# A change to a kernel

A Trainium2 kernel in Tile. Each change is traced through the code before it is run; then its result is given, and at the end why.

## The inputs

From the reference program:

~~~python
kernel_name = 'mk_decoder_preln_d1_seqx_r4_af1ab0'
~~~

The reference program's inputs, by name, type and shape:

~~~text
x: float32 [2, 512, 1024]
ctx_4096: float32 [2, 1024, 1024]
L0_attn_w_qkv: float32 [1536, 1024]
L0_attn_b_qkv: float32 [1536]
L0_attn_w_o: float32 [1024, 1024]
L0_attn_b_o: float32 [1024]
L0_xattn_x1_scale: float32 [1]
L0_xattn_x1_zp: float32 [1]
L0_xattn_x2_scale: float32 [1]
L0_xattn_x2_zp: float32 [1]
L0_ffn_W_org: float32 [1024, 1024]
L0_ffn_lora_down: float32 [8, 1024, 64]
L0_ffn_lora_up: float32 [8, 64, 1024]
L0_ffn_lora_keys: float32 [8, 128]
L0_ffn_Wq: float32 [128, 1024]
~~~

## The kernel

This version passes the check below.

~~~python
import math
from contextlib import ExitStack
import concourse.bass as bass
import concourse.tile as tile
from concourse import mybir
from concourse.masks import make_identity
from concourse._compat import with_exitstack
F32 = mybir.dt.float32
BF16 = mybir.dt.bfloat16
AF = mybir.ActivationFunctionType
ALU = mybir.AluOpType
AX = mybir.AxisListType
P = 128
B, S, D = 2, 512, 1024
NH, NKV, HD = 32, 8, 32
CTX = 1024
E, R = 8, 64
KD = 128
NT = S // P
NK = D // P
NC = NH * HD // P
KV = NKV * HD
EPS = 1e-5
QMIN, QMAX = 0.0, 255.0
ROUND = 1.5 * 2.0**23
MASKED = -1e20
BIG = 3.0e38
HALF = 128.0
IN_ORDER = {
    getattr(mybir.EngineType, n) for n in ('PE', 'DVE', 'Activation', 'Pool')
}
RING = 12
SLOT_S = (1.8, 2.3, 2.9, 3.4)
SLOT_T = (2.2, 0.6, 0.4, 0.1)
SIDE = (3.4, 2.6, 1.9, 1.7)
FILL_1 = 124.0
FILL_2 = 172.0
@with_exitstack
def kernel_body(
    ctx: ExitStack,
    tc: tile.TileContext,
    x: bass.AP,
    cx: bass.AP,
    wqT: bass.AP,
    wkvT: bass.AP,
    bqk: bass.AP,
    bv: bass.AP,
    woT: bass.AP,
    bo: bass.AP,
    qp: bass.AP,
    worgT: bass.AP,
    down: bass.AP,
    up: bass.AP,
    keysT: bass.AP,
    wqfT: bass.AP,
    cos: bass.AP,
    sin: bass.AP,
    out: bass.AP,
):
    nc = tc.nc
    ctx.enter_context(tc.manual_schedule(engines=IN_ORDER))
    stack = ctx.enter_context(ExitStack())
    pool = lambda name, bufs, on=stack, **kw: on.enter_context(tc.tile_pool(name=name, bufs=bufs, **kw))
    PSUM = bass.MemoryType.PSUM
    const = pool("const", 1)
    ring = pool("ring", RING)
    act = pool("act", 3)
    xres = pool("xres", 1)
    xnp = pool("xn", 2)
    small = pool("small", 2)
    ps_mm = pool("ps_mm", 3, space=PSUM)
    attn = ExitStack()
    kvp = pool("kv", 2, attn)
    qtp = pool("qt", 8, attn)
    rope = pool("rope", 2, attn)
    ptp = pool("pt", 1, attn)
    msp = pool("ms", 3, attn)
    ps_sc = pool("ps_sc", 1, attn, space=PSUM)
    ps_pv = pool("ps_pv", 1, attn, space=PSUM)
    def constant(shape, name, dtype=F32):
        return const.tile(shape, dtype, tag=name, name=name)
    def load_x(dst, i):
        nc.sync.dma_start(dst, x[i * P : (i + 1) * P, :])
    xt = [xres.tile([P, D], F32, tag=f"x{t}", name=f"x0_{t}") for t in range(NT)]
    load_x(xt[0], 0)
    ident = constant([P, P], "ident")
    make_identity(nc, ident)
    identb = constant([P, P], "identb", BF16)
    nc.vector.tensor_copy(identb, ident)
    ones = constant([P, P], "ones")
    nc.gpsimd.memset(ones, 1.0)
    onesb = constant([P, P], "onesb", BF16)
    nc.gpsimd.memset(onesb, 1.0)
    power = constant([P, 1], "power")
    nc.gpsimd.memset(power, -0.5)
    mask = constant([P, S], "mask", BF16)
    nc.gpsimd.memset(mask, 0.0)
    nc.gpsimd.affine_select(
        out=mask[:, S - P :],
        in_=mask[:, S - P :],
        compare_op=ALU.is_ge,
        fill=MASKED,
        base=0,
        pattern=[[-1, P]],
        channel_multiplier=1,
    )
    spread = constant([P, P], "spread", BF16)
    nc.gpsimd.memset(spread, 1.0)
    for sign, base in ((1, -3), (-1, 5)):
        nc.gpsimd.affine_select(
            out=spread,
            in_=spread,
            compare_op=ALU.is_ge,
            fill=0.0,
            base=base,
            pattern=[[-32 * sign, 4], [0, 32]],
            channel_multiplier=sign,
        )
    terms = []
    for i in range(2):
        m = constant([P, NT, 4, 32], f"terms{i}", BF16)
        nc.gpsimd.memset(m, 0.0)
        terms.append(m)
    def load_tiles(src, name, cols, per, width):
        rows = src.shape[0]
        tiles = []
        for j in range(rows // P // per):
            w = ring.tile([P, per, width], F32, tag="w", name=f"{name}{j}")
            nc.sync.dma_start(
                w, src[j * per * P : (j + 1) * per * P, cols].rearrange("(c p) n -> p c n", p=P)
            )
            tiles.append(w)
        return lambda k: tiles[k // per][:, k % per, :]
    def load_rows(src, name):
        n = src.shape[1]
        return load_tiles(src, name, slice(0, n), 1024 // n, n)
    turn = [0]
    xn_done = []
    def evacuate(dst, src):
        turn[0] += 1
        if turn[0] % 2 or not xn_done:
            nc.scalar.copy(dst, src)
        else:
            nc.vector.tensor_copy(dst, src)
    def moments(src, name):
        st = small.tile([P, 2, 6], F32, tag="bnst", name=f"st_{name}")
        for h in range(2):
            nc.vector.bn_stats(st[:, h, :], src[:, h * 512 : (h + 1) * 512])
        mv = small.tile([P, 2], F32, tag="mv", name=f"mv_{name}")
        nc.vector.bn_aggr(mv, st.rearrange("p a b -> p (a b)"))
        rstd = small.tile([P, 1], F32, tag="rstd", name=f"rstd_{name}")
        nc.vector.tensor_scalar(rstd, mv[:, 1:2], EPS, None, ALU.add)
        nc.gpsimd.tensor_tensor(rstd, rstd, power, ALU.pow)
        return mv[:, 0:1], rstd
    def normal(dst, src, mean, rstd):
        nc.vector.tensor_scalar(dst, src, mean, rstd, ALU.subtract, ALU.mult)
    def transpose_f32(dst, t, src, name):
        for g in range(NK // 4):
            ps = ps_mm.tile([P, 4, P], F32, tag="mm", name=f"tr_{name}_{g}")
            for j in range(4):
                k = 4 * g + j
                nc.tensor.transpose(ps[:, j, :], src[:, k * P : (k + 1) * P], ident)
                yield 0.11
            evacuate(dst[:, 4 * g : 4 * g + 4, t * P : (t + 1) * P], ps)
    done = set()
    queue = []
    credit = [0.0]
    at = [0]
    def step():
        key, gen = queue[0]
        try:
            us = next(gen)
            credit[0] -= us
        except StopIteration:
            queue.pop(0)
            if key[0] != "q" and key[0] != "k":
                done.add(key)
    def may_start():
        key = queue[0][0]
        if key == ("post", 0):
            return at[0] > NC
        return key[0] != "q" or key[1] < at[0] + NC - 1
    def fill(us):
        credit[0] += us
        while queue and credit[0] > 0 and may_start():
            step()
    def need(key):
        while key not in done:
            if any(k == key for k, _ in queue):
                step()
            else:
                side_piece()
    soon, side = [], []
    spare = [0.0]
    free = [False]
    def piece(us, fn, key=None, where=side):
        where.append((us, fn, key))
        if free[0]:
            side_work(100.0)
    def side_piece():
        us, fn, key = (soon or side).pop(0)
        fn()
        spare[0] -= us
        if key:
            done.add(key)
    def side_work(us):
        spare[0] = min(spare[0], 1.0) + us
        while (soon or side) and spare[0] > 0:
            side_piece()
    def force(key):
        while key not in done:
            side_piece()
    swap = [i ^ 1 for i in range(32)]
    xT, kTs, vs, qTs = {}, {}, {}, {}
    def rotate(dst, ps, bias_col, key):
        name = "_".join(map(str, key))
        bias = bqk_sb[:, bias_col : bias_col + 1]
        bias_swapped = bsw_sb[:, bias_col : bias_col + 1]
        def first():
            sh = rope.tile([P, S], F32, tag="sh", name=f"sh_{name}", bufs=1)
            nc.vector.stream_shuffle(sh, ps, swap)
            nc.vector.scalar_tensor_tensor(sh, sh, bias_swapped, sin_sb, ALU.add, ALU.mult)
            def second():
                nc.vector.scalar_tensor_tensor(dst, ps, bias, cos_sb, ALU.add, ALU.mult)
                nc.vector.tensor_tensor(dst, dst, sh, ALU.add)
            soon.insert(0, (1.5, second, key))
        piece(1.5, first, None, soon)
    def g_project(dst, b, w, bias_col, key):
        ps = ps_mm.tile([P, S], F32, tag="mm", name="pj_" + "_".join(map(str, key)))
        for k in range(NK):
            nc.tensor.matmul(ps, w(k), xT[b][:, k, :], start=(k == 0), stop=(k == NK - 1))
            yield 0.86
        rotate(dst, ps, bias_col, key)
    def g_k(b):
        kTs[b] = kvp.tile([P, 2, S], F32, tag="kT", name=f"kT{b}")
        for c in range(2):
            yield from g_project(kTs[b][:, c, :], b, wk[c], NC + c, ("k", b, c))
    def g_q(b, c):
        qTs[b, c] = qtp.tile([P, S], F32, tag="qT", name=f"qT{b}_{c}")
        yield from g_project(qTs[b, c], b, wq[c], c, ("q", b * NC + c))
    def g_v(b, tiles=range(NT)):
        if b not in vs:
            vs[b] = kvp.tile([P, NT, KV], F32, tag="v", name=f"v{b}")
        for t in tiles:
            ps = ps_mm.tile([P, KV], F32, tag="mm", name=f"v_{b}_{t}")
            for k in range(NK):
                nc.tensor.matmul(
                    ps, xT[b][:, k, t * P : (t + 1) * P], wv(k), start=(k == 0), stop=(k == NK - 1)
                )
                yield 0.43
            nc.vector.tensor_tensor(vs[b][:, t, :], ps, bv_sb, ALU.add)
    wv = load_tiles(wkvT, "wv", slice(KV, 2 * KV), 4, KV)
    for t in range(1, NT):
        load_x(xt[t], t)
    bv_sb = constant([P, KV], "bv_sb")
    nc.sync.dma_start(bv_sb, bv.broadcast_to([P, KV]))
    wk = [load_tiles(wkvT, f"wk{c}_", slice(c * P, (c + 1) * P), NK, P) for c in range(2)]
    bqk_sb = constant([P, NC + 2], "bqk_sb")
    nc.sync.dma_start(bqk_sb, bqk)
    cos_sb = constant([P, S], "cos_sb")
    nc.sync.dma_start(cos_sb, cos)
    sin_sb = constant([P, S], "sin_sb")
    nc.sync.dma_start(sin_sb, sin)
    wq = [load_tiles(wqT, f"wq{c}_", slice(c * P, (c + 1) * P), NK, P) for c in range(2)]
    x1_raw = act.tile([P, NT, D], F32, tag="act", name="x1_raw")
    for t in range(NT):
        load_x(x1_raw[:, t, :], NT + t)
    wq += [load_tiles(wqT, f"wq{c}_", slice(c * P, (c + 1) * P), NK, P) for c in range(2, NC)]
    qp_sb = constant([P, 4], "qp_sb")
    nc.sync.dma_start(qp_sb, qp.broadcast_to([P, 4]))
    keys_sb = constant([P, E], "keys_sb")
    nc.sync.dma_start(keys_sb, keysT)
    def load_bo(name):
        t = xnp.tile([P, D], F32, tag="xn", name=name)
        nc.scalar.dma_start(t, bo.broadcast_to([P, D]))
        return t
    def run(gen):
        for _ in gen:
            pass
    xT[0] = act.tile([P, NK, S], F32, tag="act", name="xT0")
    xn0 = []
    def norm_x0(t):
        xn0.append(xnp.tile([P, D], F32, tag="xn", name=f"xn_a{t}"))
        normal(xn0[t], xt[t], *moments(xt[t], f"a{t}"))
    norm_x0(0)
    norm_x0(1)
    for t in range(NT):
        run(transpose_f32(xT[0], t, xn0[t], f"a{t}"))
        if t + 2 < NT:
            norm_x0(t + 2)
        run(g_v(0, [t]))
    xn_done.append(True)
    bsw_sb = constant([P, NC + 2], "bsw_sb")
    nc.vector.stream_shuffle(bsw_sb, bqk_sb, swap)
    bo_sb = load_bo("bo0")
    def norm_x1(t):
        mean, rstd = moments(x1_raw[:, t, :], f"a{NT + t}")
        normal(x1_raw[:, t, :], x1_raw[:, t, :], mean, rstd)
    for c in range(2):
        kTs[0] = kTs[0] if c else kvp.tile([P, 2, S], F32, tag="kT", name="kT0")
        run(g_project(kTs[0][:, c, :], 0, wk[c], NC + c, ("k", 0, c)))
        side_work(10.0)
        norm_x1(c)
        nc.gpsimd.tensor_tensor(xt[c], xt[c], bo_sb, ALU.add)
    for c in range(2):
        run(g_q(0, c))
        side_work(10.0)
        norm_x1(2 + c)
        nc.gpsimd.tensor_tensor(xt[2 + c], xt[2 + c], bo_sb, ALU.add)
    inv_s = constant([P, 2], "inv_s")
    nc.vector.reciprocal(inv_s[:, 0:1], qp_sb[:, 0:1])
    nc.vector.reciprocal(inv_s[:, 1:2], qp_sb[:, 2:3])
    z_off = constant([P, 2], "z_off")
    for w in range(2):
        nc.vector.tensor_scalar(
            z_off[:, w : w + 1], qp_sb[:, 2 * w + 1 : 2 * w + 2], -1.0, HALF, ALU.mult, ALU.add
        )
    s12 = constant([P, 1], "s12")
    nc.vector.tensor_tensor(s12, qp_sb[:, 0:1], qp_sb[:, 2:3], ALU.mult)
    zs = constant([P, 2], "zs")
    nc.vector.tensor_scalar(zs, z_off, s12, None, ALU.mult)
    zz = constant([P, 1], "zz")
    nc.vector.tensor_scalar(zz, z_off[:, 0:1], zs[:, 1:2], float(CTX), ALU.mult, ALU.mult)
    def g_x1():
        xT[1] = act.tile([P, NK, S], F32, tag="act", name="xT1")
        for t in range(NT):
            yield from transpose_f32(xT[1], t, x1_raw[:, t, :], f"a{NT + t}")
    scale = 1.0 / math.sqrt(HD)
    stats, mT, invs, pts, pvs, oT = {}, {}, {}, {}, {}, {}
    def row(s):
        return slice(32 * s, 32 * s + 32)
    def scores(g, t):
        b, c = divmod(g, NC)
        klen = (t + 1) * P
        if g not in stats:
            stats[g] = small.tile([P, NT, 4, 2], F32, tag="stats", name=f"stats{g}")
        sc = ps_sc.tile([P, 4, S], F32, tag="sc", name=f"sc{g}_{t}")
        for s in range(4):
            nc.tensor.matmul(
                sc[:, s, :klen],
                qTs[b, c][row(s), t * P : (t + 1) * P],
                kTs[b][row(s), c // 4, :klen],
                start=True,
                stop=True,
            )
        for s in range(4):
            ms = msp.tile([P, S], F32, tag="ms", name=f"ms{g}_{t}_{s}")
            least = stats[g][:, t, s, 0:1]
            nc.vector.tensor_tensor_reduce(
                out=ms[:, :klen],
                in0=sc[:, s, :klen],
                in1=mask[:, S - klen :],
                scale=-scale,
                scalar=BIG,
                op0=ALU.add,
                op1=ALU.min,
                accum_out=least,
            )
            nc.scalar.activation(
                ms[:, :klen],
                ms[:, :klen],
                AF.Exp,
                bias=least,
                scale=-1.0,
                accum_out=stats[g][:, t, s, 1:2],
            )
    def split(g):
        st = stats.pop(g)
        nc.vector.reciprocal(st[:, :, :, 1], st[:, :, :, 1])
        nc.gpsimd.tensor_scalar(st[:, :, :, 0], st[:, :, :, 0], 1.0 / scale, None, ALU.mult)
        term = terms[g % 2][:, :, :, 0:6].rearrange("p t s (w i) -> p t s w i", i=3)
        nc.gpsimd.tensor_copy(term[..., 0], st)
        nc.gpsimd.tensor_tensor(st, st, term[..., 0], ALU.subtract)
        nc.gpsimd.tensor_copy(term[..., 1], st)
        nc.gpsimd.tensor_tensor(term[..., 2], st, term[..., 1], ALU.subtract)
    def turn_terms(g):
        ps = ps_mm.tile([P, NT, P], BF16, tag="mm", name=f"tm{g}")
        for t in range(NT):
            nc.tensor.transpose(
                ps[:, t, :], terms[g % 2][:, t, :, :].rearrange("p a b -> p (a b)"), identb
            )
        mT[g] = small.tile([P, S], BF16, tag="mT", name=f"mT{g}")
        nc.scalar.copy(mT[g], ps.rearrange("p a b -> p (a b)"))
    def spread_sums(g):
        invs[g] = ps_mm.tile([P, S], F32, tag="mm", name=f"inv{g}")
        nc.tensor.matmul(invs[g], spread, mT[g], start=True, stop=True)
    def keep_sums(g):
        inv_sb = small.tile([P, S], F32, tag="inv", name=f"inv_sb{g}", bufs=1)
        nc.scalar.copy(inv_sb, invs[g])
        invs[g] = inv_sb
    def weights(g, kb):
        b, c = divmod(g, NC)
        n = S - kb * P
        sc = ps_sc.tile([P, 4, S], F32, tag="sc", name=f"st{g}_{kb}")
        for s in range(4):
            nc.tensor.matmul(
                sc[:, s, :n],
                kTs[b][row(s), c // 4, kb * P : (kb + 1) * P],
                qTs[b, c][row(s), kb * P :],
                start=True,
                stop=False,
            )
        for s in range(4):
            nc.tensor.matmul(
                sc[:, s, :n],
                onesb[32 * s : 32 * s + 3, :],
                mT[g][32 * s : 32 * s + 3, kb * P :],
                start=False,
                stop=True,
            )
        pt = ptp.tile([P, 4, n], F32, tag=f"pt{kb}", name=f"pt{g}_{kb}")
        nc.scalar.activation(pt, sc[:, :, :n], AF.Exp, scale=scale)
        nc.gpsimd.affine_select(
            out=pt[:, :, :P],
            in_=pt[:, :, :P],
            compare_op=ALU.is_ge,
            fill=0.0,
            base=0,
            pattern=[[0, 4], [1, P]],
            channel_multiplier=-1,
        )
        pts[g, kb] = pt
    def attend(g, kb):
        b, c = divmod(g, NC)
        if kb == 0:
            pvs[g] = ps_pv.tile([P, S], F32, tag="pv", name=f"pv{g}")
        pt = pts.pop((g, kb))
        for s in range(4):
            h = 4 * (c // 4) + s
            nc.tensor.matmul(
                pvs[g][row(s), kb * P :],
                vs[b][:, kb, h * HD : (h + 1) * HD],
                pt[:, s, :],
                start=(kb == 0),
                stop=(kb == NT - 1),
            )
        if kb == NT - 1:
            if c == 0:
                oT[b] = act.tile([P, NC, S], F32, tag="act", name=f"oT{b}")
            nc.vector.tensor_tensor(oT[b][:, c, :], pvs.pop(g), invs.pop(g), ALU.mult)
    q1T, x3T, q2, corr, xs, hs = {}, {}, {}, {}, {}, {}
    row_sum = {}
    def load_ctx(b, on, width, dst):
        parts = [(k, c) for k in range(CTX // P) for c in range(0, D, width)]
        raws = {}
        def load(i):
            k, c = parts[i]
            raws[i] = on[0].tile([P, width], F32, tag=on[1], name=f"ctx{b}_{k}_{c}")
            nc.sync.dma_start(raws[i], cx[b][k * P : (k + 1) * P, c : c + width])
        def scaled(i):
            r = raws[i]
            nc.scalar.activation(r, r, AF.Identity, bias=qp_sb[:, 3:4], scale=inv_s[:, 1:2])
        def rounded(i):
            k, c = parts[i]
            if c == 0:
                q2[b, k] = dst(k)
            r = raws.pop(i)
            nc.vector.tensor_scalar(r, r, QMIN, QMAX, ALU.max, ALU.min)
            nc.vector.tensor_scalar(
                q2[b, k][:, c : c + width], r, ROUND, ROUND + HALF, ALU.add, ALU.subtract
            )
        n = len(parts)
        load(0)
        load(1)
        for i in range(n):
            piece(0.8, lambda i=i: scaled(i))
            def turn_over(i=i):
                rounded(i)
                if i + 2 < n:
                    load(i + 2)
            piece(1.4 * width / D + 0.2, turn_over)
    def g_columns(b):
        corr[b] = const.tile([P, D], F32, tag="corr", name=f"corr{b}")
        for h in range(2):
            cols = slice(h * 512, (h + 1) * 512)
            ps = ps_mm.tile([P, 512], F32, tag="mm", name=f"cs{b}_{h}")
            for k in range(CTX // P):
                nc.tensor.matmul(
                    ps, onesb, q2[b, k][:, cols], start=(k == 0), stop=(k == CTX // P - 1)
                )
                yield 0.22
            nc.scalar.activation(corr[b][:, cols], ps, AF.Identity, scale=zs[:, 0:1])
    def g_tokens(b, t, h, terms_, name, how):
        cols = slice(h * 512, (h + 1) * 512)
        ps = ps_mm.tile([P, 512], F32, tag="mm", name=f"{name}{b}_{t}_{h}")
        for k, (l, r) in enumerate(terms_):
            nc.tensor.matmul(
                ps, l[:, t * P : (t + 1) * P], r[:, cols], start=(k == 0), stop=(k == len(terms_) - 1)
            )
            yield 0.22 if how == "ctx" else 0.86
        xh = xs[b][t][:, cols]
        if how == "ctx":
            nc.vector.scalar_tensor_tensor(xh, ps, s12, xh, ALU.mult, ALU.add)
        else:
            nc.vector.tensor_tensor(xh, xh, ps, ALU.add)
    a1 = {}
    def quantize_rows(b, t):
        name = f"b{b}_{t}"
        xi = xs[b][t]
        got = {}
        def begin():
            got["m"] = moments(xi, name)
        def scaled():
            mean, rstd = got["m"]
            nc.vector.tensor_scalar(rstd, rstd, inv_s[:, 0:1], None, ALU.mult)
            off = small.tile([P, 1], F32, tag="off", name=f"off_{name}")
            nc.vector.scalar_tensor_tensor(off, mean, rstd, qp_sb[:, 1:2], ALU.mult, ALU.subtract)
            got["x"] = xnp.tile([P, D], F32, tag="xn", name=f"xn_{name}")
            nc.vector.tensor_scalar(got["x"], xi, rstd, off, ALU.mult, ALU.subtract)
        def rounded():
            xn = got["x"]
            nc.vector.tensor_scalar(xn, xn, QMIN, QMAX, ALU.max, ALU.min)
            a = small.tile([P, D], BF16, tag="a1", name=f"a1_{name}")
            nc.vector.tensor_scalar(a, xn, ROUND, ROUND + HALF, ALU.add, ALU.subtract)
            a1[b, t] = a
            got["t"] = small.tile([P, 1], F32, tag="total", name=f"total_{name}")
            nc.scalar.activation(xn, a, AF.Copy, accum_out=got["t"])
        def corrected():
            total = got["t"]
            nc.vector.tensor_scalar(total, total, zs[:, 1:2], zz, ALU.mult, ALU.add)
            nc.vector.scalar_tensor_tensor(xi, xi, total, corr[b], ALU.add, ALU.add)
        piece(1.9, begin)
        piece(1.5, scaled)
        piece(1.5, rounded, ("a1", b, t))
        piece(1.6, corrected, ("corrected", b, t))
    def g_turn_a(b, t):
        force(("a1", b, t))
        if b not in q1T:
            q1T[b] = act.tile([P, NK, S], BF16, tag="act", name=f"q1T{b}")
        ps = ps_mm.tile([P, NK, P], BF16, tag="mm", name=f"ta{b}_{t}")
        for k in range(NK):
            nc.tensor.transpose(ps[:, k, :], a1[b, t][:, k * P : (k + 1) * P], identb)
            yield 0.06
        evacuate(q1T[b][:, :, t * P : (t + 1) * P], ps)
    x3 = {}
    def norm_rows(b, t):
        got = {}
        def begin():
            got["m"] = moments(xs[b][t], f"c{b}_{t}")
        def end():
            x3[b, t] = xnp.tile([P, D], F32, tag="xn", name=f"xn_c{b}_{t}")
            normal(x3[b, t], xs[b][t], *got["m"])
        piece(1.9, begin)
        piece(1.0, end, ("x3", b, t))
    xsums = {}
    def g_turn_x(b, t):
        force(("x3", b, t))
        if b not in x3T:
            x3T[b] = act.tile([P, NK, S], F32, tag="act", name=f"x3T{b}")
            xsums[b] = small.tile([P, NT, NK], F32, tag="xsums", name=f"xsums{b}")
        yield from transpose_f32(x3T[b], t, x3.pop((b, t)), f"c{b}_{t}")
        nc.vector.tensor_reduce(
            xsums[b][:, t, :], x3T[b][:, :, t * P : (t + 1) * P], AX.X, ALU.add
        )
    coefs = {}
    NE = E * R // P
    kscale = 1.0 / (S * math.sqrt(KD))
    def g_route(b, wqf):
        xsum = small.tile([P, NK], F32, tag="xsum", name=f"xsum{b}")
        nc.vector.tensor_reduce(xsum, xsums[b].rearrange("p t k -> p k t"), AX.X, ALU.add)
        psq = ps_mm.tile([P, 1], F32, tag="mm", name=f"psq{b}")
        for k in range(NK):
            nc.tensor.matmul(
                psq, wqf(k), xsum[:, k : k + 1], start=(k == 0), stop=(k == NK - 1)
            )
            yield 0.25
        qcol = small.tile([P, 1], F32, tag="qcol", name=f"qcol{b}")
        nc.vector.tensor_copy(qcol, psq)
        qrep = small.tile([P, P], F32, tag="a1", name=f"qrep{b}")
        nc.vector.tensor_scalar(qrep, ones, qcol, None, ALU.mult)
        coefs[b] = qrep
    def g_route2(b):
        pss = ps_mm.tile([P, E], F32, tag="mm", name=f"pss{b}")
        nc.tensor.matmul(pss, coefs[b], keys_sb, start=True, stop=True)
        yield 0.3
        rmax = small.tile([P, 1], F32, tag="rmax", name=f"rmax{b}")
        nc.vector.tensor_reduce(rmax, pss, AX.X, ALU.max)
        nc.vector.tensor_scalar(rmax, rmax, -kscale, None, ALU.mult)
        ex = small.tile([P, E], F32, tag="ex", name=f"ex{b}")
        rden = small.tile([P, 1], F32, tag="rden", name=f"rden{b}")
        nc.scalar.activation(ex, pss, AF.Exp, bias=rmax, scale=kscale, accum_out=rden)
        nc.vector.reciprocal(rden, rden)
        coef = small.tile([P, NE], F32, tag="coef", name=f"coef{b}")
        pairs = ex.rearrange("p (j e) -> p j e", e=2)
        for e in range(2):
            half = slice(e * R, (e + 1) * R)
            nc.vector.tensor_scalar(
                coef[half, :], pairs[half, :, e], rden[half, :], None, ALU.mult
            )
        coefs[b] = coef
    def g_hidden(b, j, wdown):
        if j % 2 == 0:
            hs[b, j // 2] = ring.tile([P, 2, S], F32, tag="w", name=f"hs{b}_{j // 2}")
        ps = ps_mm.tile([P, S], F32, tag="mm", name=f"h{b}_{j}")
        for k in range(NK):
            nc.tensor.matmul(
                ps,
                wdown(k)[:, j * P : (j + 1) * P],
                x3T[b][:, k, :],
                start=(k == 0),
                stop=(k == NK - 1),
            )
            yield 0.86
        nc.scalar.activation(hs[b, j // 2][:, j % 2, :], ps, AF.Copy, scale=coefs[b][:, j : j + 1])
    def g_post(b, wo, more):
        i0 = b * NT
        w = {}
        def half(t, h, terms_, name, how=""):
            yield from g_tokens(b, t, h, terms_, name, how)
        def W(t, h):
            yield from half(t, h, [(oT[b][:, k, :], wo(k)) for k in range(NC)], "wo")
            if h and t < NT - 1:
                quantize_rows(b, t)
        def A(t):
            yield from g_turn_a(b, t)
        def C(t):
            force(("corrected", b, t))
            for h in range(2):
                yield from half(t, h, [(q1T[b][:, k, :], q2[b, k]) for k in range(NK)], "ct", "ctx")
            norm_rows(b, t)
        def X(t):
            yield from g_turn_x(b, t)
        def B_(t, h):
            yield from half(t, h, [(x3T[b][:, k, :], w["org"](k)) for k in range(NK)], "wb")
        yield from g_columns(b)
        yield from W(0, 0)
        yield from W(0, 1)
        for t in range(1, NT):
            yield from W(t, 0)
            yield from A(t - 1)
            yield from W(t, 1)
            if t == NT - 1:
                w["org"] = load_rows(worgT, f"worg{b}_")
                yield from X(0)
                quantize_rows(b, t)
            yield from C(t - 1)
        yield from B_(0, 0)
        yield from A(NT - 1)
        yield from X(1)
        yield from B_(0, 1)
        yield from C(NT - 1)
        wqf = load_rows(wqfT, f"wqf{b}_")
        wdown = load_rows(down, f"down{b}_")
        if more:
            more()
        yield from B_(1, 0)
        yield from X(2)
        yield from B_(1, 1)
        yield from B_(2, 0)
        yield from B_(2, 1)
        yield from X(3)
        yield from B_(3, 0)
        yield from g_route(b, wqf)
        yield from B_(3, 1)
        yield from g_route2(b)
        wup = load_rows(up, f"up{b}_")
        for j in range(NE):
            yield from g_hidden(b, j, wdown)
        for t in range(NT):
            for h in range(2):
                yield from half(t, h, [(hs[b, j // 2][:, j % 2, :], wup(j)) for j in range(NE)], "up")
            nc.sync.dma_start(out[(i0 + t) * P : (i0 + t + 1) * P, :], xs[b][t])
    def q_work(i):
        return (("q", i), g_q(i // NC, i % NC))
    queue += [q_work(2), ("x1", g_x1()), q_work(3), ("v1", g_v(1)), ("k1", g_k(1))]
    queue += [q_work(i) for i in range(4, B * NC)]
    q2_0, q2_1 = [], []
    def into_0(k):
        if k % 2 == 0:
            q2_0.append(ring.tile([P, 2, D], BF16, tag="w", name=f"q2_0_{k // 2}"))
        return q2_0[k // 2][:, k % 2, :]
    def into_1(k):
        if not q2_1:
            q2_1.append(act.tile([P, CTX // P, D], BF16, tag="act", name="q2_1"))
        return q2_1[0][:, k, :]
    last = B * NC
    slots = NC * (sum(SLOT_S) + sum(SLOT_T))
    rate = FILL_1 / (slots + sum(SLOT_S))
    for g in range(last + 1):
        at[0] = g
        if g == NC + 1:
            rate = FILL_2 / (slots - sum(SLOT_S))
        if g == NC:
            need(("k", 1, 1))
        for j in range(NT):
            t = NT - 1 - j
            if g < last:
                if j == 0:
                    need(("q", min(g + 1, last - 1)))
                scores(g, t)
            if j == 0 and g:
                if g >= 2:
                    attend(g - 2, NT - 1)
                fill(rate * SLOT_S[t] / 2)
                turn_terms(g - 1)
                fill(rate * SLOT_S[t] / 2)
                spread_sums(g - 1)
            else:
                fill(rate * SLOT_S[t])
            if g:
                weights(g - 1, j)
                if not j:
                    keep_sums(g - 1)
            side_work(SIDE[j])
            if g:
                if j:
                    attend(g - 1, j - 1)
                fill(rate * SLOT_T[j])
        if g < last:
            split(g)
        if g == 3:
            load_ctx(0, (xnp, "xn"), D, into_0)
        if g == NC - 1:
            wo_0 = load_rows(woT, "wo0_")
            xs[0] = xt
            queue.append((("post", 0), g_post(0, wo_0, lambda: load_ctx(1, (rope, "raw"), D // 2, into_1))))
    attend(last - 1, NT - 1)
    while soon or side:
        side_piece()
    attn.close()
    free[0] = True
    tail = pool("tail", 13)
    xs[1] = []
    bo_sb = load_bo("bo1")
    for t in range(NT):
        xi = tail.tile([P, D], F32, tag="w", name=f"x1_{t}")
        load_x(xi, NT + t)
        nc.gpsimd.tensor_tensor(xi, xi, bo_sb, ALU.add)
        xs[1].append(xi)
    tiles = []
    for k in range(NC):
        w = tail.tile([P, D], F32, tag="w", name=f"wo1_{k}")
        nc.sync.dma_start(w, woT[k * P : (k + 1) * P, :])
        tiles.append(w)
    queue.append((("post", 1), g_post(1, lambda k: tiles[k], None)))
    need(("post", 1))
_OUTS = [((B * S, D), "float32")]
def _layout(i):
    import numpy as np
    f32 = np.float32
    w, bias = np.asarray(i["L0_attn_w_qkv"]), np.asarray(i["L0_attn_b_qkv"])
    heads = [4 * (4 * (c // 4) + s) + c % 4 for c in range(NC) for s in range(4)]
    perm = np.concatenate([np.arange(h * HD, (h + 1) * HD) for h in heads])
    qd = NH * HD
    inv_freq = 1.0 / np.power(f32(10000.0), np.arange(0, HD, 2, dtype=f32) / f32(HD))
    ang = np.arange(S, dtype=f32)[None, :] * inv_freq.astype(f32)[:, None]
    cos = np.tile(np.repeat(np.cos(ang), 2, axis=0), (P // HD, 1))
    sign = np.tile(np.array([-1.0, 1.0], f32), P // 2)[:, None]
    sin = np.tile(np.repeat(np.sin(ang), 2, axis=0), (P // HD, 1)) * sign
    qk_bias = np.concatenate([bias[:qd][perm], bias[qd : qd + KV]])
    given = {
        "x": np.asarray(i["x"]).reshape(B * S, D),
        "ctx": np.asarray(i["ctx_4096"]),
        "wqT": w[:qd][perm].T,
        "wkvT": w[qd:].T,
        "bqk": qk_bias.reshape(NC + 2, P).T,
        "bv": bias[qd + KV :].reshape(1, KV),
        "woT": np.asarray(i["L0_attn_w_o"]).T[perm],
        "bo": np.asarray(i["L0_attn_b_o"]).reshape(1, D),
        "qp": np.concatenate(
            [np.asarray(i[f"L0_xattn_{n}"]).reshape(1) for n in ("x1_scale", "x1_zp", "x2_scale", "x2_zp")]
        ).reshape(1, 4),
        "worgT": np.asarray(i["L0_ffn_W_org"]).T,
        "down": np.asarray(i["L0_ffn_lora_down"]).transpose(1, 0, 2).reshape(D, E * R),
        "up": np.asarray(i["L0_ffn_lora_up"]).reshape(E * R, D),
        "keysT": np.asarray(i["L0_ffn_lora_keys"]).T,
        "wqfT": np.asarray(i["L0_ffn_Wq"]).T,
        "cos": cos.astype(f32),
        "sin": sin.astype(f32),
    }
    return {f"in_{n}_dram": np.ascontiguousarray(a) for n, a in given.items()}
def kernel(**inputs):
    import numpy as _np
    import concourse.bacc as _bacc
    import concourse.tile as _tile
    from concourse import mybir as _mybir
    from concourse.bass_utils import run_bass_kernel_spmd as _run
    nc = _bacc.Bacc("TRN2", target_bir_lowering=False, num_devices=1)
    arrays = _layout(inputs)
    args = []
    for name, a in arrays.items():
        args.append(nc.dram_tensor(name, a.shape, _mybir.dt.from_np(a.dtype), kind="ExternalInput").ap())
    for i, (shape, dtype) in enumerate(_OUTS):
        dt = _mybir.dt.from_np(_np.dtype(dtype))
        args.append(nc.dram_tensor(f"out_{i}_dram", shape, dt, kind="ExternalOutput").ap())
    with _tile.TileContext(nc) as tc:
        kernel_body(tc, *args)
    r = _run(nc, [arrays], core_ids=[0])
    return r.results[0]["out_0_dram"].reshape(B, S, D)
~~~

## The check

Each version is built for the chip and then run in the instruction-level simulator with its race detector on. The run must end, and the outputs must be finite and agree with the reference within bounds. A version can fail by a data race, a semaphore race, a deadlock, NaN or inf, wrong values, a read of memory that it has not written, or a refusal by the build. The simulator fills memory that was never written with NaN and refuses most reads of bytes that still belong to an earlier tile. Tile gives a tile its slot at its first write; tiles of one tag take their slots in the order in which the code first writes them, while other ready work may be reordered; a deadlock over slots is found when the kernel is built.

## Change 1, to the kernel above

~~~diff
--- before.py
+++ after.py
@@ -31,9 +31,9 @@
 }
 RING = 12
 SLOT_S = (1.8, 2.3, 2.9, 3.4)
-SLOT_T = (2.2, 0.6, 0.4, 0.1)
-SIDE = (3.4, 2.6, 1.9, 1.7)
-FILL_1 = 124.0
+SLOT_T = (0.3, 1.7, 0.6, 0.4)
+SIDE = (1.8, 2.9, 2.6, 2.4)
+FILL_1 = 135.0
 FILL_2 = 172.0
 @with_exitstack
 def kernel_body(
@@ -72,7 +72,7 @@
     attn = ExitStack()
     kvp = pool("kv", 2, attn)
     qtp = pool("qt", 8, attn)
-    rope = pool("rope", 2, attn)
+    rope = pool("rope", 1, attn)
     ptp = pool("pt", 1, attn)
     msp = pool("ms", 3, attn)
     ps_sc = pool("ps_sc", 1, attn, space=PSUM)
@@ -162,24 +162,30 @@
                 nc.tensor.transpose(ps[:, j, :], src[:, k * P : (k + 1) * P], ident)
                 yield 0.11
             evacuate(dst[:, 4 * g : 4 * g + 4, t * P : (t + 1) * P], ps)
-    done = set()
+    now = [0.0]
+    done = {}
+    def finish(key):
+        done[key] = now[0]
+    def ready(key, us):
+        return key in done and now[0] >= done[key] + us
     queue = []
     credit = [0.0]
-    at = [0]
+    at = [0.0]
     def step():
         key, gen = queue[0]
         try:
             us = next(gen)
             credit[0] -= us
+            now[0] += us
         except StopIteration:
             queue.pop(0)
             if key[0] != "q" and key[0] != "k":
-                done.add(key)
+                finish(key)
     def may_start():
         key = queue[0][0]
         if key == ("post", 0):
-            return at[0] > NC
-        return key[0] != "q" or key[1] < at[0] + NC - 1
+            return at[0] >= NC + 1.5
+        return key[0] != "q" or key[1] <= at[0] + NC - 2.25
     def fill(us):
         credit[0] += us
         while queue and credit[0] > 0 and may_start():
@@ -193,19 +199,23 @@
     soon, side = [], []
     spare = [0.0]
     free = [False]
-    def piece(us, fn, key=None, where=side):
-        where.append((us, fn, key))
+    def piece(us, fn, key=None, where=side, apart=False):
+        where.append((us, fn, key, apart))
         if free[0]:
-            side_work(100.0)
+            side_piece()
     def side_piece():
-        us, fn, key = (soon or side).pop(0)
+        us, fn, key, _ = (soon or side).pop(0)
         fn()
         spare[0] -= us
         if key:
-            done.add(key)
+            finish(key)
     def side_work(us):
         spare[0] = min(spare[0], 1.0) + us
-        while (soon or side) and spare[0] > 0:
+        begun = False
+        while soon or (side and not (begun and side[0][3])):
+            if spare[0] <= 0:
+                break
+            begun = begun or not soon
             side_piece()
     def force(key):
         while key not in done:
@@ -217,13 +227,13 @@
         bias = bqk_sb[:, bias_col : bias_col + 1]
         bias_swapped = bsw_sb[:, bias_col : bias_col + 1]
         def first():
-            sh = rope.tile([P, S], F32, tag="sh", name=f"sh_{name}", bufs=1)
+            sh = rope.tile([P, S], F32, tag="sh", name=f"sh_{name}")
             nc.vector.stream_shuffle(sh, ps, swap)
             nc.vector.scalar_tensor_tensor(sh, sh, bias_swapped, sin_sb, ALU.add, ALU.mult)
             def second():
                 nc.vector.scalar_tensor_tensor(dst, ps, bias, cos_sb, ALU.add, ALU.mult)
                 nc.vector.tensor_tensor(dst, dst, sh, ALU.add)
-            soon.insert(0, (1.5, second, key))
+            soon.insert(0, (1.5, second, key, False))
         piece(1.5, first, None, soon)
     def g_project(dst, b, w, bias_col, key):
         ps = ps_mm.tile([P, S], F32, tag="mm", name="pj_" + "_".join(map(str, key)))
@@ -296,17 +306,19 @@
     def norm_x1(t):
         mean, rstd = moments(x1_raw[:, t, :], f"a{NT + t}")
         normal(x1_raw[:, t, :], x1_raw[:, t, :], mean, rstd)
+    norm_x1(0)
+    norm_x1(1)
+    kTs[0] = kvp.tile([P, 2, S], F32, tag="kT", name="kT0")
     for c in range(2):
-        kTs[0] = kTs[0] if c else kvp.tile([P, 2, S], F32, tag="kT", name="kT0")
         run(g_project(kTs[0][:, c, :], 0, wk[c], NC + c, ("k", 0, c)))
-        side_work(10.0)
-        norm_x1(c)
-        nc.gpsimd.tensor_tensor(xt[c], xt[c], bo_sb, ALU.add)
-    for c in range(2):
-        run(g_q(0, c))
-        side_work(10.0)
+        need(("k", 0, c))
         norm_x1(2 + c)
-        nc.gpsimd.tensor_tensor(xt[2 + c], xt[2 + c], bo_sb, ALU.add)
+    run(g_q(0, 0))
+    need(("q", 0))
+    def add_bo(xi, bo_sb):
+        nc.vector.tensor_tensor(xi, xi, bo_sb, ALU.add)
+    for t in range(NT):
+        piece(1.4, lambda t=t: add_bo(xt[t], bo_sb))
     inv_s = constant([P, 2], "inv_s")
     nc.vector.reciprocal(inv_s[:, 0:1], qp_sb[:, 0:1])
     nc.vector.reciprocal(inv_s[:, 1:2], qp_sb[:, 2:3])
@@ -343,6 +355,7 @@
                 start=True,
                 stop=True,
             )
+        now[0] += 0.2 + 0.86 * klen / S
         for s in range(4):
             ms = msp.tile([P, S], F32, tag="ms", name=f"ms{g}_{t}_{s}")
             least = stats[g][:, t, s, 0:1]
@@ -385,7 +398,7 @@
         invs[g] = ps_mm.tile([P, S], F32, tag="mm", name=f"inv{g}")
         nc.tensor.matmul(invs[g], spread, mT[g], start=True, stop=True)
     def keep_sums(g):
-        inv_sb = small.tile([P, S], F32, tag="inv", name=f"inv_sb{g}", bufs=1)
+        inv_sb = small.tile([P, S], F32, tag="inv", name=f"inv_sb{g}")
         nc.scalar.copy(inv_sb, invs[g])
         invs[g] = inv_sb
     def weights(g, kb):
@@ -408,6 +421,7 @@
                 start=False,
                 stop=True,
             )
+        now[0] += 0.2 + 1.1 * n / S
         pt = ptp.tile([P, 4, n], F32, tag=f"pt{kb}", name=f"pt{g}_{kb}")
         nc.scalar.activation(pt, sc[:, :, :n], AF.Exp, scale=scale)
         nc.gpsimd.affine_select(
@@ -434,41 +448,51 @@
                 start=(kb == 0),
                 stop=(kb == NT - 1),
             )
+        now[0] += 0.3 + 0.86 * (S - kb * P) / S
         if kb == NT - 1:
             if c == 0:
                 oT[b] = act.tile([P, NC, S], F32, tag="act", name=f"oT{b}")
             nc.vector.tensor_tensor(oT[b][:, c, :], pvs.pop(g), invs.pop(g), ALU.mult)
     q1T, x3T, q2, corr, xs, hs = {}, {}, {}, {}, {}, {}
     row_sum = {}
-    def load_ctx(b, on, width, dst):
+    def load_ctx(b, bufs, dst):
+        width = bufs[0].shape[-1]
         parts = [(k, c) for k in range(CTX // P) for c in range(0, D, width)]
-        raws = {}
+        n = len(parts)
         def load(i):
-            k, c = parts[i]
-            raws[i] = on[0].tile([P, width], F32, tag=on[1], name=f"ctx{b}_{k}_{c}")
-            nc.sync.dma_start(raws[i], cx[b][k * P : (k + 1) * P, c : c + width])
+            if i < n:
+                k, c = parts[i]
+                nc.sync.dma_start(bufs[i % len(bufs)], cx[b][k * P : (k + 1) * P, c : c + width])
         def scaled(i):
-            r = raws[i]
+            r = bufs[i % len(bufs)]
             nc.scalar.activation(r, r, AF.Identity, bias=qp_sb[:, 3:4], scale=inv_s[:, 1:2])
         def rounded(i):
             k, c = parts[i]
             if c == 0:
                 q2[b, k] = dst(k)
-            r = raws.pop(i)
+            r = bufs[i % len(bufs)]
             nc.vector.tensor_scalar(r, r, QMIN, QMAX, ALU.max, ALU.min)
             nc.vector.tensor_scalar(
                 q2[b, k][:, c : c + width], r, ROUND, ROUND + HALF, ALU.add, ALU.subtract
             )
-        n = len(parts)
-        load(0)
-        load(1)
-        for i in range(n):
-            piece(0.8, lambda i=i: scaled(i))
-            def turn_over(i=i):
-                rounded(i)
-                if i + 2 < n:
-                    load(i + 2)
-            piece(1.4 * width / D + 0.2, turn_over)
+        def part(i):
+            if i:
+                rounded(i - 1)
+                load(i - 1 + len(bufs))
+            if i < n:
+                scaled(i)
+        def begin():
+            for i in range(len(bufs)):
+                load(i)
+        piece(0.1, begin)
+        if len(bufs) == 2:
+            piece(0.1, lambda: None, None, side, True)
+            for i in range(n):
+                piece(0.3, lambda i=i: scaled(i), None, side, True)
+                piece(1.5, lambda i=i: (rounded(i), load(i + 2)), None, side, True)
+        else:
+            for i in range(n + 1):
+                piece(1.0, lambda i=i: part(i), None, side, True)
     def g_columns(b):
         corr[b] = const.tile([P, D], F32, tag="corr", name=f"corr{b}")
         for h in range(2):
@@ -520,9 +544,9 @@
             nc.vector.tensor_scalar(total, total, zs[:, 1:2], zz, ALU.mult, ALU.add)
             nc.vector.scalar_tensor_tensor(xi, xi, total, corr[b], ALU.add, ALU.add)
         piece(1.9, begin)
-        piece(1.5, scaled)
+        piece(1.5, scaled, None, side, True)
         piece(1.5, rounded, ("a1", b, t))
-        piece(1.6, corrected, ("corrected", b, t))
+        piece(1.6, corrected, ("corrected", b, t), side, True)
     def g_turn_a(b, t):
         force(("a1", b, t))
         if b not in q1T:
@@ -541,7 +565,7 @@
             x3[b, t] = xnp.tile([P, D], F32, tag="xn", name=f"xn_c{b}_{t}")
             normal(x3[b, t], xs[b][t], *got["m"])
         piece(1.9, begin)
-        piece(1.0, end, ("x3", b, t))
+        piece(1.0, end, ("x3", b, t), side, True)
     xsums = {}
     def g_turn_x(b, t):
         force(("x3", b, t))
@@ -609,7 +633,7 @@
             yield from g_tokens(b, t, h, terms_, name, how)
         def W(t, h):
             yield from half(t, h, [(oT[b][:, k, :], wo(k)) for k in range(NC)], "wo")
-            if h and t < NT - 1:
+            if h:
                 quantize_rows(b, t)
         def A(t):
             yield from g_turn_a(b, t)
@@ -622,47 +646,68 @@
             yield from g_turn_x(b, t)
         def B_(t, h):
             yield from half(t, h, [(x3T[b][:, k, :], w["org"](k)) for k in range(NK)], "wb")
+        def org():
+            w["org"] = load_rows(worgT, f"worg{b}_")
+            return iter(())
+        def fetch():
+            w["qf"] = load_rows(wqfT, f"wqf{b}_")
+            w["down"] = load_rows(down, f"down{b}_")
+            if more:
+                more()
+            return iter(())
+        def key(name, *a):
+            return (name, b, *a)
+        tiles = range(NT)
+        all_w = [(key("W", t, h), 0.0) for t in tiles for h in range(2)]
+        all_c = [(key("C", t), 0.0) for t in tiles]
+        all_x = [(key("X", t), 0.0) for t in tiles]
+        units = [(key("org"), all_w if b == 0 else [], org), (key("fetch"), all_c, fetch)]
+        for t in tiles:
+            units.append((key("A", t), [(("a1", b, t), 2.0)], lambda t=t: A(t)))
+            units.append(
+                (
+                    key("C", t),
+                    [(key("A", t), 1.5), (("corrected", b, t), 1.0)],
+                    lambda t=t: C(t),
+                )
+            )
+            units.append(
+                (key("X", t), [(("x3", b, t), 2.0), (key("org"), 0.0)] + all_w, lambda t=t: X(t))
+            )
+        units.append((key("R1"), all_x + [(key("X", NT - 1), 2.5), (key("fetch"), 0.0)], lambda: g_route(b, w["qf"])))
+        units.append((key("R2"), [(key("R1"), 1.5)], lambda: g_route2(b)))
+        for t in tiles:
+            for h in range(2):
+                units.append((key("W", t, h), [], lambda t=t, h=h: W(t, h)))
+        for t in tiles:
+            for h in range(2):
+                units.append((key("B", t, h), [(key("X", t), 1.5)], lambda t=t, h=h: B_(t, h)))
         yield from g_columns(b)
-        yield from W(0, 0)
-        yield from W(0, 1)
-        for t in range(1, NT):
-            yield from W(t, 0)
-            yield from A(t - 1)
-            yield from W(t, 1)
-            if t == NT - 1:
-                w["org"] = load_rows(worgT, f"worg{b}_")
-                yield from X(0)
-                quantize_rows(b, t)
-            yield from C(t - 1)
-        yield from B_(0, 0)
-        yield from A(NT - 1)
-        yield from X(1)
-        yield from B_(0, 1)
-        yield from C(NT - 1)
-        wqf = load_rows(wqfT, f"wqf{b}_")
-        wdown = load_rows(down, f"down{b}_")
-        if more:
-            more()
-        yield from B_(1, 0)
-        yield from X(2)
-        yield from B_(1, 1)
-        yield from B_(2, 0)
-        yield from B_(2, 1)
-        yield from X(3)
-        yield from B_(3, 0)
-        yield from g_route(b, wqf)
-        yield from B_(3, 1)
-        yield from g_route2(b)
+        while units:
+            for i, (name, deps, fn) in enumerate(units):
+                if all(ready(*d) for d in deps):
+                    break
+            else:
+                i = min(
+                    range(len(units)),
+                    key=lambda i: sum(d[0] not in done for d in units[i][1]),
+                )
+                name, deps, fn = units[i]
+                for d, _ in deps:
+                    force(d)
+            units.pop(i)
+            yield from fn()
+            finish(name)
         wup = load_rows(up, f"up{b}_")
         for j in range(NE):
-            yield from g_hidden(b, j, wdown)
+            yield from g_hidden(b, j, w["down"])
         for t in range(NT):
             for h in range(2):
                 yield from half(t, h, [(hs[b, j // 2][:, j % 2, :], wup(j)) for j in range(NE)], "up")
             nc.sync.dma_start(out[(i0 + t) * P : (i0 + t + 1) * P, :], xs[b][t])
     def q_work(i):
         return (("q", i), g_q(i // NC, i % NC))
-    queue += [q_work(2), ("x1", g_x1()), q_work(3), ("v1", g_v(1)), ("k1", g_k(1))]
+    queue += [q_work(1), q_work(2), ("x1", g_x1()), q_work(3), ("v1", g_v(1)), ("k1", g_k(1))]
     queue += [q_work(i) for i in range(4, B * NC)]
     q2_0, q2_1 = [], []
     def into_0(k):
@@ -673,47 +718,51 @@
         if not q2_1:
             q2_1.append(act.tile([P, CTX // P, D], BF16, tag="act", name="q2_1"))
         return q2_1[0][:, k, :]
+    def ctx_1():
+        raw = rope.tile([P, S], F32, tag="raw", name="ctx_raw")
+        load_ctx(1, [cos_sb, sin_sb, raw], into_1)
+    fill(3.0)
     last = B * NC
-    slots = NC * (sum(SLOT_S) + sum(SLOT_T))
-    rate = FILL_1 / (slots + sum(SLOT_S))
+    slots = sum(SLOT_S) + sum(SLOT_T)
+    rate = FILL_1 / (sum(SLOT_S) + NC * slots + sum(SLOT_S[2:]) + sum(SLOT_T[:2]))
     for g in range(last + 1):
-        at[0] = g
-        if g == NC + 1:
-            rate = FILL_2 / (slots - sum(SLOT_S))
-        if g == NC:
-            need(("k", 1, 1))
         for j in range(NT):
+            at[0] = g + j / NT
             t = NT - 1 - j
+            if g == NC + 1 and j == 2:
+                rate = FILL_2 / (NC * slots - sum(SLOT_S))
             if g < last:
                 if j == 0:
-                    need(("q", min(g + 1, last - 1)))
+                    need(("q", g))
+                    if g == NC:
+                        need(("k", 1, 1))
                 scores(g, t)
+            fill(rate * SLOT_S[t])
+            if j == 1 and g:
+                spread_sums(g - 1)
+            now_kb = (g - 2, NT - 1) if j == 0 else (g - 1, j - 1)
+            last_kb = (g - 2, j + 2) if j < 2 else (g - 1, j - 2)
+            if now_kb[0] >= 0:
+                weights(*now_kb)
+            if last_kb[0] >= 0:
+                attend(*last_kb)
+            if j == 1 and g:
+                keep_sums(g - 1)
+            side_work(SIDE[j])
             if j == 0 and g:
-                if g >= 2:
-                    attend(g - 2, NT - 1)
-                fill(rate * SLOT_S[t] / 2)
                 turn_terms(g - 1)
-                fill(rate * SLOT_S[t] / 2)
-                spread_sums(g - 1)
-            else:
-                fill(rate * SLOT_S[t])
-            if g:
-                weights(g - 1, j)
-                if not j:
-                    keep_sums(g - 1)
-            side_work(SIDE[j])
-            if g:
-                if j:
-                    attend(g - 1, j - 1)
-                fill(rate * SLOT_T[j])
+            fill(rate * SLOT_T[j])
         if g < last:
             split(g)
         if g == 3:
-            load_ctx(0, (xnp, "xn"), D, into_0)
+            raws = [xnp.tile([P, D], F32, tag="xn", name=f"ctx_raw{i}") for i in range(2)]
+            load_ctx(0, raws, into_0)
         if g == NC - 1:
             wo_0 = load_rows(woT, "wo0_")
             xs[0] = xt
-            queue.append((("post", 0), g_post(0, wo_0, lambda: load_ctx(1, (rope, "raw"), D // 2, into_1))))
+            queue.append((("post", 0), g_post(0, wo_0, ctx_1)))
+    weights(last - 1, NT - 1)
+    attend(last - 1, NT - 2)
     attend(last - 1, NT - 1)
     while soon or side:
         side_piece()
@@ -725,7 +774,7 @@
     for t in range(NT):
         xi = tail.tile([P, D], F32, tag="w", name=f"x1_{t}")
         load_x(xi, NT + t)
-        nc.gpsimd.tensor_tensor(xi, xi, bo_sb, ALU.add)
+        add_bo(xi, bo_sb)
         xs[1].append(xi)
     tiles = []
     for k in range(NC):
~~~

### Trace

1. The diff, in order.
 - Constants: SLOT_T, SIDE and FILL_1 change. They only pace emission.
 - `rope` goes from 2 buffers to 1 (tags `sh`, `raw`).
 - `done` becomes a dict of times. `now`, `ready` and `finish` are new, and `may_start` has new thresholds.
 - `piece` gains `apart`. In free mode it runs one `side_piece`.
 - Prologue: `norm_x1` is reordered, only q0 is projected up front, and the `bo` adds become DVE side pieces.
 - `inv` goes from 1 buffer to 2 in `small`.
 - `load_ctx` works on fixed buffers: two `xn` tiles for b=0, and `cos_sb`, `sin_sb` and one `raw` for b=1.
 - `g_post` becomes a list of `units` with dependencies. `quantize_rows` now follows every W(t,1).
 - Main loop: weights and attend shift by one slot, and `turn_terms` and `spread_sums` move.

2. Space. `inv` grows by 512·4 = 2048 B. `raw` was [P,512] F32 in two buffers and is now in one, so 2048 B go away. `sh` was already single. The net change is zero while the attention pools are open, and PSUM pools are unchanged at 3+4+1 = 8 banks. Closed.

3. Is xT1 first written, and x1_raw finished with, before oT0 needs a third `act` slot holder to leave? oT0 is first written in attend(0,3), emitted at g=2, j=1 (`last_kb = (g - 2, j + 2)`). Ahead of x1 the queue holds q1 and q2, 2·6.88 = 13.76, and x1 itself costs 32·0.11 = 3.52, so 17.28 in all. The rate is 135/125.9 = 1.07. `fill(3.0)` plus all of g=0 (13.4·1.07 = 14.4) gives 17.4, so x1 is out by about the end of g=0. That ordering holds.

4. Do the shifted attention slots clash? weights(g-1,0) comes at j=1 and attend(g-1,0) at j=2, while attend(g-2,3) comes at j=1. The single `pv` bank is therefore drained by the multiply at j=1 before `start` at j=2. Each `pt{kb}` is written a slot before it is read and is rewritten a whole g later. `inv` with two buffers: keep_sums(g-1) follows the multiply that reads invs[g-2]. `mT` is written in turn_terms at j=0, after weights(g-2,3). For qT with 8 slots, q i needs weights(i-8,3), emitted at g=i-6, j=0; `key[1] <= at[0] + NC - 2.25` admits q i only from at = i-5.75, which is j=1 of that g. All agree.

5. Can overwriting `cos_sb` and `sin_sb` spoil a rotation? `ctx_1` is called from the fetch unit of post 0, which stands behind q15 in the queue. Rotations sit in `soon`, popped before `side`, so the second rotate piece of q15 is emitted before the first DMA into `cos_sb`, and Tile orders that write after the reads.

6. The `xn` pool: `xnp = pool("xn", 2)` is unchanged. Who takes its slots in post? `quantize_rows` takes one in `scaled` (`got["x"] = xnp.tile(...)`) and frees it after `rounded`. `norm_rows` takes one in `end` (`x3[b, t] = xnp.tile(...)`), held until the transposes of X(t). In the old order X(0) came before quantize(3) and C(2), and C(1) came after quantize(2), so two slots were enough.

7. Which order do the units now give? Take b=1, where `free[0]` is True and each `piece` runs at once, so emission is fixed by the code alone. W units have no dependencies but stand late in the list. A, C and X go first when ready, and every X carries `+ all_w`. From time 0, ignoring org and columns:
 - W(0,0), W(0,1): then quantize 0 is emitted (xn0). A(0) needs 2.0 more.
 - W(1,0), 6.88: A(0) is now ready and runs. C(0) needs 1.5 more.
 - W(1,1): quantize 1 is emitted (xn1). C(0) is ready and runs for 16·0.22 = 3.52, and `norm_rows` emits x3[1,0]. Now 3.52 ≥ 2.0, so A(1) runs, 0.48.
 - X(0) is not ready because `all_w` is incomplete. C(1) needs 1.5. W(2,0) runs.
 - C(1) is ready and runs, and `norm_rows` emits x3[1,1].
 - W(2,1): quantize 2 is emitted (xn2).
 - X(0) is still blocked and A(2) needs 2.0. W(3,0) runs.
 - A(2) has `("a1",1,2)` in `done` for 6.88 and is emitted.
 - W(3,1), then X(0).

8. Are the slots there for xn2? First writes of tag `xn` run xn0, xn1, x3[1,0], x3[1,1], xn2. xn0 and xn1 are finished with, so x3[1,0] and x3[1,1] occupy both slots. xn2 is first written by the `tensor_scalar` in `scaled`, on DVE. Its slot needs the transposes of X(0) (or X(1)), the only readers that release x3.

9. Can PE reach X(0) without that DVE instruction? `IN_ORDER` contains PE and DVE under `manual_schedule`, so each runs as emitted. On PE, A(2) precedes X(0): `nc.tensor.transpose(ps[:, k, :], a1[b, t]...)` reads a1[1,2]. That tile is written by `rounded`, on DVE, after `scaled`, and from the xn2 data. The cycle is: DVE `scaled` of (1,2) waits for release of x3[1,0]; that release waits for X(0) on PE; X(0) stands behind A(2) on PE; A(2) waits for `rounded`, which stands behind `scaled`. Nothing else releases an `xn` slot.

10. Does some other detail avoid it? The times in `now` are a model at emission; `finish` marks a1[1,2] done when its code is emitted, not when it runs. X(0) cannot move up because `all_w` contains W(3,0) and W(3,1). It is there with cause: oT1, q2_1 and q1T1 fill the three `act` slots, so x3T1 needs oT1 gone. `bo1` also uses `xn`, but its last reader is the `add_bo` on xs[1][3], which precedes post 1.

11. Post 0 has the same unit list with side pieces paced by `side_work`. If its C(0) and C(1) norms are emitted before quantize 2's `scaled`, the same knot forms there earlier; pacing may prevent it. The fallback branch's `force(d)` on a unit key could run out of pieces if taken with a C missing, but W and B units usually stay ready; that is only a possibility.

12. Weighing: attention slots, space and the reuse of cos and sin hold. The two x3 tiles held across all W units, with a third `xn` writer between them and their release, block for certain in post 1 on the printed order. The forecast is a slot deadlock found when the kernel is built.

Verdict before the run: it deadlocks (chance of passing: 6 in 100).

### Result

The version deadlocked.

~~~text
DeadlockException: Deadlock detected!
Tile q2_0_3_2046 (needed by I-2048, InstTensorScalarPtr from kernel.py::475) is waiting for a slot of tag 'w' of pool 'ring' (bufs=12); all of that tag's slots are held by q2_0_0_1280, q2_0_1_1516, q2_0_2_1810, wo0_0_1858, wo0_1_1860, wo0_2_1862, wo0_3_1864, wo0_4_1866, wo0_5_1868, wo0_6_1870, wo0_7_1872, wq7_0_168.
Tile st7_3_2073 (needed by I-2074, InstMatmult from kernel.py::409) is waiting for a slot of tag 'sc' of pool 'ps_sc' (bufs=1); all of that tag's slots are held by sc9_3_2056.
If the tiles on a line above must be live at the same time, raise bufs= for their tag or give some of them another tag.
  line 835, in kernel: with _tile.TileContext(nc) as tc:
~~~

## Trying a fix

The first line stops DVE I-2048, the first write of q2_0_3, on ring tag w: three q2_0 tiles, eight wo0 tiles and wq7_0 hold all 12 slots. `apart` on the ctx pieces allows one per `side_work`. q2_0_3 belongs to `rounded(6)`, the 16th piece; only 16 calls run over g=4..7, and rotations use some. So wo0_0_1858 to wo0_7_1872 come first. wq7_0 leaves after q15 on PE, behind st7_3_2073, which needs sc9_3_2056 read by DVE behind I-2048. The repair must write every q2_0 tile before wo0; draining at the wo0 load keeps the pacing elsewhere. The same slip stands on xn: trace steps 8 and 9 let two x3 tiles precede a quantize tile. Normalisation must follow all W, with X(t-2) emitted.

~~~diff
--- before.py
+++ after.py
@@ -642,5 +642,7 @@
             for h in range(2):
                 yield from half(t, h, [(q1T[b][:, k, :], q2[b, k]) for k in range(NK)], "ct", "ctx")
+        def N(t):
             norm_rows(b, t)
+            return iter(())
         def X(t):
             yield from g_turn_x(b, t)
@@ -662,7 +664,10 @@
         all_c = [(key("C", t), 0.0) for t in tiles]
         all_x = [(key("X", t), 0.0) for t in tiles]
-        units = [(key("org"), all_w if b == 0 else [], org), (key("fetch"), all_c, fetch)]
+        all_n = [(key("N", t), 0.0) for t in tiles]
+        units = [(key("org"), all_w if b == 0 else [], org), (key("fetch"), all_c + all_n, fetch)]
         for t in tiles:
             units.append((key("A", t), [(("a1", b, t), 2.0)], lambda t=t: A(t)))
+            before = [(key("X", t - 2), 0.0)] if t > 1 else []
+            units.append((key("N", t), [(key("C", t), 0.0)] + before + all_w, lambda t=t: N(t)))
             units.append(
                 (
@@ -673,5 +678,9 @@
             )
             units.append(
-                (key("X", t), [(("x3", b, t), 2.0), (key("org"), 0.0)] + all_w, lambda t=t: X(t))
+                (
+                    key("X", t),
+                    [(("x3", b, t), 2.0), (key("N", t), 0.0), (key("org"), 0.0)] + all_w,
+                    lambda t=t: X(t),
+                )
             )
         units.append((key("R1"), all_x + [(key("X", NT - 1), 2.5), (key("fetch"), 0.0)], lambda: g_route(b, w["qf"])))
@@ -691,5 +700,8 @@
                 i = min(
                     range(len(units)),
-                    key=lambda i: sum(d[0] not in done for d in units[i][1]),
+                    key=lambda i: (
+                        any(d[0] in [u[0] for u in units] for d in units[i][1]),
+                        sum(d[0] not in done for d in units[i][1]),
+                    ),
                 )
                 name, deps, fn = units[i]
@@ -759,4 +771,8 @@
             load_ctx(0, raws, into_0)
         if g == NC - 1:
+            owed = spare[0]
+            while len(q2_0) < CTX // P // 2:
+                side_piece()
+            spare[0] = owed
             wo_0 = load_rows(woT, "wo0_")
             xs[0] = xt
~~~

The wv and wk tiles are finished with before q4, so four ring slots serve q2_0 ahead of wo0. All quantize writes to xn now precede the x3 writes, and each x3 write finds at most one other x3 tile unread. Space is unchanged. The fallback picks only units whose unit dependencies are finished. The risk left is post 0, where paced pieces could still order a1, mm or act tiles badly; that looks less likely than a pass. Chance of passing: 77 in 100.

The patched version passed the check.

The run confirms that the patched version builds and passes; it was not run on a chip. The drain cures the `w` knot and gives up the `apart` spacing of the pieces it pulls forward. The `N` units and the fallback hunk were not tested alone. "The repair must write every q2_0 tile before wo0" is too strong: q2_0_3 could also be first written after q15, when the slot of wq7_0 comes free, and still ahead of the post 0 work that reads it. "Normalisation must follow all W" is too strong: enough separate x3 slots, given the space, would also serve, and early norms are given up. For `a1`, `W(t, 1)` still relies on pacing to follow `A(t-2)`.

## Why change 1 failed

Slots of one tag are given in the order of first writes, and an in-order engine cannot pass a write that lacks its slot. A late first write is therefore safe only if a slot is free or some holder is released by work that does not itself wait behind that write. Here the first release would come from q15, which `may_start` admits only from at = 9.25. On PE it stands behind the blocked `weights(7, 3)` of g=9, j=0, which waits for DVE behind the write. The rule comes from the code and the message.

Before the change a call could run several pieces: `rounded(6)` had 6·(0.8+1.6) + 0.8 = 15.2 of side work ahead of it, against 38.4 in g=4 to 7, less rotations. Time bound it, not the number of calls.

The same rule covers `xn`, by derivation and not by a message: a quantize tile must not be first written while two x3 tiles hold both slots and their transposes stand on PE behind work that needs that quantize tile.

On a chip. The build stops while the instructions are being ordered, so no program exists and nothing reaches a chip.

The trace in hindsight. The outcome was reached by a wrong cause: steps 7 to 10 blame tag `xn` in post 1, while the build stuck on tag `w` near g=9, before post 1.

Step 12 decided it. Its "block for certain in post 1" cannot be the first failure. No step counted `ring`, though step 1 listed `apart`.

The unit order of steps 7 to 9 recounts correctly, so that `xn` cycle stands as derived, but no run showed it alone; the patched version mends it together with `w`. Step 11's doubt about post 0 is not settled for the unpatched units, since the patch changes them.

To carry over. When a change slows or reorders deferred pieces that first-write tiles of a shared tag, recount that tag's slots at each later bulk load: check that the deferred tiles are written before it, or that some holder can be released by work the in-order engines can still reach.
